# A change to a kernel

A Trainium2 kernel in raw Bass. Each change is traced through the code before it is run; then its result is given, and at the end why.

## The inputs

The reference program's inputs, by name, type and shape:

~~~text
x: float32 [32, 64, 1024]
itok_B_0_15: int32 [32]
L0_cond_weights: float32 [16, 64, 64]
L0_ffn_w: float32 [1024, 1024]
L0_ffn_b: float32 [1024]
L1_cond_weights: float32 [16, 64, 64]
L1_ffn_q_weight: int32 [1024, 1024]
L1_ffn_q_scale: float32 [16384]
L1_ffn_bias: float32 [1024]
L1_ffn_lora_A: float32 [8, 1024]
L1_ffn_lora_B: float32 [1024, 8]
~~~

## The kernel

This version passes the check below. Parts that the changes do not touch are left out, as marked.

~~~python
from contextlib import ExitStack
import numpy as np
import concourse.bass as bass
from concourse import mybir
F32 = mybir.dt.float32
F32R = mybir.dt.float32r
I32 = mybir.dt.int32
ALU = mybir.AluOpType
ACT = mybir.ActivationFunctionType
P = 128
BANK = 512
THRESHOLD = 0.05
LORA_SCALING = 32.0 / 8.0
NF4_LEVELS = [-1.0, -0.6961928009986877, -0.5250730514526367, -0.39491748809814453,
              -0.28444138169288635, -0.18477343022823334, -0.09105003625154495, 0.0,
              0.07958029955625534, 0.16093020141124725, 0.24611230194568634, 0.33791524171829224,
              0.44070982933044434, 0.5626170039176941, 0.7229568362236023, 1.0]
NF4_ZERO = 7
def line_through(a, level_a, b, level_b):
    f = np.float32
    want = (f(level_a), f(level_b))
    def near(v):
        up = down = f(v)
        yield up
        for _ in range(200):
            up, down = np.nextafter(up, f(9)), np.nextafter(down, f(-9))
            yield up
            yield down
# ... lines 29 to 33 left out
def nf4_lines():
    f = np.float32
    lv = [f(x) for x in NF4_LEVELS]
    z = NF4_ZERO
    def first_line(a, b):
        want = abs(lv[a]), abs(lv[b])
        middle = (float(want[1]) - float(want[0])) / (b - a)
        for i in range(-8, 9):
            slope = f(middle + i * float(np.spacing(f(abs(middle)))))
            offset = f(-a * float(slope))
            add = f(float(want[0]) - (a * float(slope) + float(offset)))
            if all(f(f(q * float(slope) + float(offset)) + add) == w for q, w in zip((a, b), want)):
                return (float(slope), float(offset)), float(add)
        raise ValueError("no such line")
    sides = []
    for way in (1, -1):
        line, add = first_line(z + way, z + 2 * way)
        lines = [line]
        for k in (3, 5, 7):
            a, b = z + way * k, z + way * (k + 1)
            lines.append(line_through(a, abs(lv[a]), b, abs(lv[b])) if b >= 0 else (-0.5, 1.0))
        sides.append((lines, add))
    for q in range(16):
        value = []
        for lines, add in sides:
            first, *others = (f(q * float(f(s)) + float(f(o))) for s, o in lines)
            value.append(max(f(first + f(add)), *others, f(0)))
        assert value[0] - value[1] == lv[q], q
    return sides
def build(nc, x, itok, mix0, w0, b0, mix1, q_weight, q_scale, b1, lora_a, lora_b, out):
    B, C, T = x.shape
    NCOND = mix0.shape[0]
    G = q_scale.shape[0] * 64 // T // T * (T // 64)
    R = lora_a.shape[0]
    NT = B * C // P
    KB = T // P
    NH = T // BANK
    HB = KB // NH
    ND = KB * NH
    GH = G // NH
    NL = 4
    NC = NL - 1
    LR = 2
    SP = 3
    QS = 3
    NM = 4
    LAST = 2 * NT - 1
    F = 4
    XS = 4
    WARM = 10
    SB = NT + 4
    NP = (2 * NT - SB) // 2
    assert C * 2 == P and NH == 2 and ND == NT and G == 16 and R == 8
    sides = nf4_lines()
    x_v = x.rearrange("(t s) c f -> t (s c) f", s=2)
    out_v = out.rearrange("(t s) c f -> t (s c) f", s=2)
    w0_v = w0.rearrange("(k p) o -> k p o", p=P)
    q_v = q_weight.rearrange("(h o p) (k i) -> h k p o i", h=NH, p=P, i=P)
    scale_v = q_scale.rearrange("(o p g) -> p o g", p=P, g=G)
    lora_b_v = lora_b.rearrange("(o p) r -> p o r", p=P)
    BOTH = (2, 4, 6)
    SIGNED = tuple(k for k in range(KB) if k not in BOTH)
    ABS = (0, 1, 3, 2, 5, 4, 7, 6)
    B11, B21, B22, B12, T1, T2, T3, T4 = range(8)
    PIECES = [(j + HB * (r // 2), (0, 1, 1, 0)[r]) for j in range(HB) for r in range(4)]
    BLOCK = (B11, B12, B22, B21)
    A12, A11, S1, S2, S3, S4, A22 = range(7)
    PRODUCTS = ((A12, B21, 0), (A11, B11, 1), (S1, T1, 2), (S2, T2, 3), (S3, T3, 0), (S4, B22, 1),
                (A22, T4, 2))
    NPR = len(PRODUCTS)
    U, V = range(2)
    TAKES = ((0, 0, 0), (1, 0, 0), (3, U, None), (2, V, None), (4, 1, 0), (4, 1, 1), (5, 0, 1), (6, 1, 0))
    NTK = len(TAKES)
    SUMS = ((U, 1, 0), (V, 1, 1), (V, 0, 1))
    W_ORDER = (T1, T2, B11, B21, B22, T3, B12)
    NTS = 12
    COMPLETE = ((T1, 3), (T3, 5), (T2, 6), (T4, 10))
    def share(total, m):
        m = min(m, NH * NT - 3)
        whole = 3 * NH * F + 10 * (NH * (NT - F) - 3)
        return total * (3 * min(m, NH * F) + 10 * max(0, m - NH * F)) // whole
    def sums_by(m):
        return NTS * HB * (m - NH * NT) // (NH * (SB - NT))
    def ready_in(d):
        return next(m for m in range(NH * NT) if share(2 * NC * ND, m + 1) >= 2 * NC * (d + 1))
    def turned_in(d):
        return max(NH * F, ready_in(d) + 2)
    def bank_of(q):
        if q >= NH * NT:
            return q % F
        return q % F if q < 2 * F else (q - 2 * F) % 3
    def had_bank(q):
        return max((p for p in range(q) if bank_of(p) == bank_of(q)), default=-1)
    with ExitStack() as ctx:
        def sb(name, shape, dt, until=ctx):
            return until.enter_context(nc.sbuf_tensor(name, shape, dt))
        def ps(name, shape):
            return ctx.enter_context(nc.psum_tensor(name, shape, F32))
        def sem(name):
            return ctx.enter_context(nc.semaphore(name))
        tok = sb("tok", [1, B], I32)
        b_raw = sb("b_raw", [P, KB, R], F32)
        X = sb("X", [P, XS, T], F32)
        hh = sb("hh", [P, 2, KB, P], F32R)
        hl = sb("hl", [P, 2, KB, P], F32R)
        ys = sb("ys", [P, F, BANK], F32)
        col_scale = sb("col_scale", [P, T], F32)
        bias = sb("bias", [P, T], F32)
        bias1 = sb("bias1", [P, T], F32)
        mix = sb("mix", [P, NM, P], F32)
        loraA = sb("loraA", [P, T], F32R)
        loraB = sb("loraB", [P, T], F32R)
        scales = sb("scales", [P, KB, G], F32)
        ident = sb("ident", [P, P], F32)
        ones = sb("ones", [P, P], F32)
        q_raw = sb("q_raw", [P, QS, HB, P], I32)
        side_p = sb("side_p", [P, SP, BANK], F32)
        side_n = sb("side_n", [P, BANK], F32)
        with ExitStack() as first_use:
            T0 = sb("T0", [P, NH, KB, BANK], F32R, first_use)
        W_T4 = sb("W_T4", [P, 2, HB, BANK], F32R)
        side_S1 = sb("side_S1", [P, 2, BANK], F32R)
        plain_sums = sb("plain_sums", [P, NH * KB - 2 * HB - 2, BANK], F32)
        with ExitStack() as first_use:
            x_first = sb("x_first", [P, F, T], F32, first_use)
        W01 = sb("W01", [P, NPR, 2, HB // 2, BANK], F32R)
        with ExitStack() as first_use:
            w_in = sb("w_in", [P, KB, T], F32, first_use)
            h23 = sb("h23", [P, 2, 2, KB, P], F32R, first_use)
            a_in = sb("a_in", [P, T], F32, first_use)
            b_wide = sb("b_wide", [P, KB, P], F32, first_use)
        W23 = sb("W23", [P, NPR, 2, HB // 2, BANK], F32R)
        def w1(part, c, j):
            if c == T4:
                return W_T4[:, part, j, :]
            return (W01, W23)[j // 2][:, W_ORDER.index(c), part, j % 2, :]
        def w_raw(k, n):
            return w_in[:, k, n * BANK:(n + 1) * BANK]
        a_raw = a_in[:, :]
        def high(g):
            if g in (2, 3):
                return h23[:, 0, g - 2, :, :]
            return hh[:, g % 2, :, :]
        def low(g):
            if g in (2, 3):
                return h23[:, 1, g - 2, :, :]
            return hl[:, g % 2, :, :]
        def x_of(g):
            if g < F:
                return x_first[:, g, :]
            return X[:, g % XS, :]
        def half(g, n):
            return x_of(g)[:, n * BANK:(n + 1) * BANK]
        def side(o, part):
            places = {A12: (0, 0), A11: (0, 1), S2: (1, 0), S3: (1, 1)}
            if o in places:
                buf, h = places[o]
                return (hh, hl)[part][:, buf, h * HB:(h + 1) * HB, :]
            if o == S1:
                at = side_S1[:, part, :]
            else:
                at = w1(part, B12, {S4: 0, A22: 2}[o])
            return at.rearrange("p (b c) -> p b c", b=HB)
        def plain(i):
            return plain_sums[:, i, :]
        xT = ps("xT", [P, NH, HB, P])
# ... lines 200 to 202 left out
        wT_flat = acc[:, 3, :]
        def turned(g, h):
            if g in (1, 3):
                return acc[:, 2 + h, :].rearrange("p (b c) -> p b c", b=HB)
            if g >= SB and g % 2:
                return spare[:, h, :].rearrange("p (b c) -> p b c", b=HB)
            return xT[:, h, :, :]
        def turned_flat(g, h):
            return turned(g, h).rearrange("p b c -> p (b c)")
        def flat(h):
            return xT[:, h, :, :].rearrange("p b c -> p (b c)")
# ... lines 214 to 216 left out
        s_spill = [sem(f"s_spill{t}") for t in range(F)]
# ... lines 218 to 232 left out
        s_acc = sem("s_acc")
# ... lines 234 to 256 left out
        s_loraB = sem("s_loraB")
        s_line = sem("s_line")
        s_max = sem("s_max")
        s_lev = sem("s_lev")
        s_wn = sem("s_wn")
        s_wT = sem("s_wT")
        s_Wh = sem("s_Wh")
        s_Wl = sem("s_Wl")
        s_res1 = sem("s_res1")
        s_T = sem("s_T")
        s_Th = sem("s_Th")
        def need(eng, s, v):
            if v > 0:
                eng.wait_ge(s, v)
        def bank_free(eng, q):
            left = had_bank(q)
            if left >= NH * NT:
                eng.wait_ge(s_res1, left - NH * NT + 1)
            elif left >= 0:
                eng.wait_ge(s_ys, left + 1)
        def tile_done(eng, t):
            eng.wait_ge(s_res0, F + t + 1 if t < F else NH * (t + 1))
        def t_plain(c):
            return plain({T1: 1, T3: 3, T2: 4, T4: 5}[c])
        def sum_of(i):
            return ys[:, i, :]
        def arrived(eng, g):
            if g < F:
                eng.wait_ge(s_x0[g], 16)
            else:
                eng.wait_ge(s_xin[g % XS], 16 * (g // XS))
        def left_count(g):
            return 16 * (g // XS + (1 if g >= SB + 2 * (NP - 1) else 0))
        def taken(p, a):
            return NTK * p + a + 1
        def load_condition(eng, g, s):
            table = mix1 if g >= NT else mix0
            c = eng.value_load(tok[0:1, 2 * (g % NT) + s:2 * (g % NT) + s + 1],
                               min_val=0, max_val=NCOND - 1)
            eng.dma_start(mix[s * C:(s + 1) * C, g % NM, s * C:(s + 1) * C],
                          table[bass.ds(c, 1)].rearrange("a c d -> c (a d)")
                          ).then_inc(s_mix[g % NM], 16)
        def load_weights(eng, k, n):
            eng.dma_start(w_raw(k, n), w0_v[k][:, n * BANK:(n + 1) * BANK]).then_inc(s_win[n * KB + k], 16)
        def last_of(tile, n=None):
            return max(a for a in range(NTK) if TAKES[a][1] == tile and TAKES[a][2] is not None
                       and n in (None, TAKES[a][2]))
        block = ctx.enter_context(nc.Block())
        @block.sync
        def _(sp):
            def load_x(g):
                if g < F:
                    sp.dma_start(x_of(g), x_v[g]).then_inc(s_x0[g], 16)
                    return
                if g // XS > 1:
                    sp.wait_ge(s_left[g % XS], left_count(g - XS))
                src = out_v[g - NT] if g >= NT else x_v[g]
                sp.dma_start(x_of(g), src).then_inc(s_xin[g % XS], 16)
            def load_mix(g):
                need(sp, s_xT, NH * (g - NM + 1))
                for s in range(2):
                    load_condition(sp, g, s)
            def load_q(d):
                k, n = PIECES[d]
                need(sp, s_line, 2 * NL * (d - QS + 1))
                sp.dma_start(q_raw[:, d % QS, :, :], q_v[n, k]).then_inc(s_qin[d % QS], 16)
            def spill(t):
                tile_done(sp, t)
                sp.dma_start(out_v[t], x_of(t)).then_inc(s_spill[t] if t < F else s_left[t % XS], 16)
            def store_one(g):
                sp.wait_ge(s_res1, NH * (g - NT + 1))
                sp.dma_start(out_v[g - NT], x_of(g)).then_inc(s_left[g % XS], 16)
            def store(p, tile):
                g = SB + 2 * p + tile
                sp.wait_ge(s_take, taken(p, last_of(tile)))
                sp.dma_start(out_v[g - NT], x_of(g)).then_inc(s_left[g % XS], 16)
            def store_half(p, tile, n):
                g = SB + 2 * p + tile
                sp.wait_ge(s_take, taken(p, last_of(tile, n)))
                sp.dma_start(out_v[g - NT][:, n * BANK:(n + 1) * BANK], half(g, n)
                             ).then_inc(s_left[g % XS], 16)
# ... lines 338 to 409 left out
            for t in range(F):
                sp.wait_ge(s_spill[t], 16)
            for k in range(XS):
                g = max(g for g in range(F, LAST + 1) if g % XS == k)
                sp.wait_ge(s_left[k], left_count(g))
        @block.gpsimd
        def _(pool):
            def add_bias(g):
                arrived(pool, g)
                pool.wait_ge(s_b1 if g >= NT else s_b0, 16)
                pool.wait_ge(s_xT, NH * (g + 1))
                pool.tensor_tensor(x_of(g), x_of(g), (bias1 if g >= NT else bias)[:, :], ALU.add
                                   ).then_inc(s_xb, 1)
            def result_half(q):
                t, n = q % F, q // F
                pool.wait_ge(s_xb, t + 1)
                pool.wait_ge(s_ys, q + 1)
                pool.tensor_tensor(half(t, n), half(t, n), ys[:, t, :], ALU.add).then_inc(s_res0, 1)
            def result(g):
                pool.wait_ge(s_xb, g + 1)
                pool.wait_ge(s_ys, NH * (g + 1))
                at = NH * g % F
                pool.tensor_tensor(x_of(g), x_of(g),
                                   ys[:, at:at + NH, :].rearrange("p a f -> p (a f)"), ALU.add
                                   ).then_inc(s_res0, NH)
            def sums(n, start, stop):
                cols = slice(n * BANK, (n + 1) * BANK)
                for j in range(start, stop):
                    pool.wait_ge(s_abs, n * KB + j + 1)
                    if j == 1:
                        pool.tensor_tensor(col_scale[:, cols], w_raw(ABS[0], n), w_raw(ABS[1], n),
                                           ALU.add).then_inc(s_sum, 1)
                    else:
                        pool.wait_ge(s_sum, n * (KB - 1) + j - 1)
                        pool.tensor_tensor(col_scale[:, cols], col_scale[:, cols],
                                           w_raw(ABS[j], n), ALU.add).then_inc(s_sum, 1)
            def weight(d):
                k, n = PIECES[d]
                lev = side_p[:, d % SP, :]
                pool.wait_ge(s_max, 2 * NC * (d + 1))
                pool.tensor_tensor(lev, lev, side_n[:, :], ALU.subtract).then_inc(s_lev, 1)
                pool.wait_ge(s_lev, d + 1)
                sc = scales[:, n * HB:(n + 1) * HB, 2 * k:2 * k + 2].unsqueeze(3).to_broadcast(
                    [P, HB, 2, P // 2])
                lev4 = lev.rearrange("p (o g i) -> p o g i", o=HB, g=2)
                pool.tensor_tensor(lev4, lev4, sc, ALU.mult).then_inc(s_wn, 1)
            def weights_of(m):
                for d in range(ND):
                    if ready_in(d) == m:
                        weight(d)
            def low_side(p, i):
                o = (S1, S2, S3, S4)[i - 1]
                pool.wait_ge(s_sideh, NPR * p + o + 1)
                pool.tensor_tensor(side(o, 1).rearrange("p b c -> p (b c)"), plain(i),
                                   side(o, 0).rearrange("p b c -> p (b c)").bitcast(F32), ALU.subtract
                                   ).then_inc(s_Sl, 1)
            def add_sum(p, i):
                which, tile, n = SUMS[i]
                pool.wait_ge(s_xb, SB + 2 * p + tile + 1)
                pool.wait_ge(s_take, taken(p, 2 + which))
                t = half(SB + 2 * p + tile, n)
                pool.tensor_tensor(t, t, sum_of(which), ALU.add).then_inc(s_sum2, 1)
            pool.memset(ident[:, :], 0.0).then_inc(s_zero, 1)
            pool.wait_ge(s_zero, 1)
# ... lines 474 to 519 left out
        def _(act):
            def high_x(g, h):
                act.wait_ge(s_xT, NH * g + h + 1)
                if g >= F and h == 0:
                    act.wait_ge(s_acc, F + g - 3 if g < F + 2 else NH * (g - 1))
                act.activation(high(g)[:, h * HB:(h + 1) * HB, :], turned(g, h), ACT.Copy
                               ).then_inc(s_hh, 1)
            def signs(n, k):
                i = n * KB + k
                act.wait_ge(s_win[i], 16)
                need(act, s_T0, i - 1)
                act.activation(spare[:, i % 2, :], w_raw(k, n), ACT.Sign).then_inc(s_sign, 1)
                act.wait_ge(s_sign, n * len(SIGNED) + SIGNED.index(k) + 1)
            def absolute(n, k):
                if k in BOTH:
                    act.wait_ge(s_T0, n * KB + k + 1)
                act.activation(w_raw(k, n), w_raw(k, n), ACT.Abs).then_inc(s_abs, 1)
            def colscale(n):
                act.wait_ge(s_colsum, n + 1)
                act.activation(col_scale[:, n * BANK:(n + 1) * BANK], flat(n), ACT.Copy,
                               scale=1.0 / T).then_inc(s_colscale, 1)
            def lines(start, stop):
                for u in range(start, stop):
                    d, number = divmod(u, 2 * NL)
                    sign, j = divmod(number, NL)
                    slope, offset = sides[sign][0][j]
                    if number == 0:
                        act.wait_ge(s_qin[d % QS], 16 * (d // QS + 1))
                    if j == 0 and sign == 0:
                        need(act, s_wT, d - SP + 1)
                        dst = side_p[:, d % SP, :]
                    elif j == 0:
                        need(act, s_lev, d)
                        dst = side_n[:, :]
                    else:
                        c = NC * sign + j - 1
                        need(act, s_max, 2 * NC * d + c - LR + 1)
                        if d == 0:
                            act.wait_ge(s_T0, NH * KB)
                        dst = spare[:, c % LR, :]
                    act.activation(dst, q_raw[:, d % QS, :, :].rearrange("p o i -> p (o i)"), ACT.Copy,
                                   scale=slope, bias=offset).then_inc(s_line, 1)
            def high_w(d):
                act.wait_ge(s_wT, d + 1)
                if d == 0:
                    act.wait_ge(s_acc, NH * F)
                act.activation(w1(0, BLOCK[d % 4], d // 4), wT_flat, ACT.Copy).then_inc(s_Wh, 1)
            def high_sums(start, stop):
                for u in range(start, stop):
                    j, step = divmod(u, NTS)
                    for c, at in COMPLETE:
                        if step + 1 == at:
                            act.wait_ge(s_T, u + 1)
                            if u + 1 == COMPLETE[0][1]:
                                for t in range(F):
                                    act.wait_ge(s_spill[t], 16)
                            act.activation(w1(0, c, j), t_plain(c), ACT.Copy).then_inc(s_Th, 1)
            def high_A(p, o, h):
                g = SB + 2 * p + (o == A22)
                act.wait_ge(s_xT, NH * g + h + 1)
                if p == 0:
                    act.wait_ge(s_acc, NH * SB if o == A22 else NH * (SB - 1))
                else:
                    act.wait_ge(s_prod, NPR * (p - 1) + o + 1)
                act.activation(side(o, 0), turned(g, h), ACT.Copy).then_inc(s_sideh, 1)
            def copy_A21(p):
                act.wait_ge(s_xT, NH * (SB + 2 * p + 1) + 1)
                if p == 0:
                    act.wait_ge(s_T, NTS * HB)
                else:
                    act.wait_ge(s_S, 4 * p)
                act.activation(plain(0), turned_flat(SB + 2 * p + 1, 0), ACT.Copy).then_inc(s_c21, 1)
            def high_S(p, i):
                o = (S1, S2, S3, S4)[i - 1]
                act.wait_ge(s_S, 4 * p + i)
                if p == 0:
                    act.wait_ge(s_acc, NH * SB)
                else:
                    act.wait_ge(s_prod, NPR * (p - 1) + o + 1)
                act.activation(side(o, 0).rearrange("p b c -> p (b c)"), plain(i), ACT.Copy
                               ).then_inc(s_sideh, 1)
            def copy_product(p):
                act.wait_ge(s_prod, NPR * p + 2)
                if p == 0:
                    act.wait_ge(s_res0, NH * NT)
                else:
                    act.wait_ge(s_take, taken(p - 1, 2))
                act.activation(sum_of(2), acc[:, PRODUCTS[1][2], :], ACT.Copy).then_inc(s_p1, 1)
            def left_A(p):
                high_A(p, A12, 1)
                high_A(p, A11, 0)
            def left_S(p):
                copy_A21(p)
                for i in range(1, 5):
                    high_S(p, i)
                high_A(p, A22, 1)
# ... lines 616 to 651 left out
            colscale(0)
            signs(1, 5)
            absolute(1, 5)
            absolute(1, 4)
            signs(1, 7)
            absolute(1, 7)
            absolute(1, 6)
            act.wait_ge(s_ain, 64)
            act.activation(loraA[:, :], a_raw, ACT.Copy).then_inc(s_ah, 1)
            per = 2 * NL * ND
            for g in range(SB):
                if g == 1:
                    colscale(1)
                if g == 2:
                    for h in range(NH):
                        act.wait_ge(s_bT, h + 1)
                        act.activation(loraB[:, h * BANK:(h + 1) * BANK], flat(h), ACT.Copy
                                       ).then_inc(s_loraB, 1)
                for m in (NH * g, NH * g + 1):
                    for d in range(ND):
                        if turned_in(d) == m - 1:
                            high_w(d)
                    if F <= g < SB - 1 and m % NH == 0:
                        high_x(g + 1, 0)
                        high_x(g + 1, 1)
                    elif m == NH * SB - 2:
                        left_A(0)
                    if g < NT:
                        lines(share(per, m), share(per, m + 1))
                    else:
                        high_sums(sums_by(m), sums_by(m + 1))
                    if m == NH * F - 2:
                        high_x(F, 0)
                        high_x(F, 1)
            left_S(0)
            for p in range(NP):
                copy_product(p)
                if p + 1 < NP:
                    left_A(p + 1)
                    left_S(p + 1)
        @block.vector
        def _(dve):
            def low_x(g, h):
                dve.wait_ge(s_hh, NH * g + h + 1)
                blocks = slice(h * HB, (h + 1) * HB)
                dve.tensor_tensor(low(g)[:, blocks, :], turned(g, h),
                                  high(g)[:, blocks, :].bitcast(F32), ALU.subtract
                                  ).then_inc(s_hl, 1)
            def ternary(n, k):
                i = n * KB + k
                if k in SIGNED:
                    dve.wait_ge(s_abs, n * KB + ABS.index(k) + 1)
                else:
                    dve.wait_ge(s_win[i], 16)
                    need(dve, s_T0, i - 1)
                    dve.tensor_scalar(spare[:, i % 2, :], w_raw(k, n), -THRESHOLD, None, ALU.is_le
                                      ).then_inc(s_neg, 1)
                    dve.wait_ge(s_neg, n * len(BOTH) + BOTH.index(k) + 1)
                dve.scalar_tensor_tensor(T0[:, n, k, :], w_raw(k, n), THRESHOLD, spare[:, i % 2, :],
                                         ALU.is_ge, ALU.mult if k in SIGNED else ALU.subtract
                                         ).then_inc(s_T0, 1)
            def leave_y(q):
                n = q // F if q < 2 * F else q % NH
                dve.wait_ge(s_acc, q + 1)
                if q >= NH * NT:
                    g = q // NH
# ... lines 718 to 723 left out
                dve.tensor_tensor(ys[:, q % F, :], acc[:, bank_of(q), :],
                                  col_scale[:, n * BANK:(n + 1) * BANK], ALU.mult).then_inc(s_ys, 1)
            def maxima(start, stop):
                for v in range(start, stop):
                    d, c = divmod(v, 2 * NC)
                    sign, j = divmod(c, NC)
                    dst = side_n[:, :] if sign else side_p[:, d % SP, :]
                    dve.wait_ge(s_line, 2 * NL * d + NL * sign + j + 2)
                    if j > 0:
                        dve.wait_ge(s_max, v)
                    if j == 0:
                        ins = dve.scalar_tensor_tensor(dst, dst, sides[sign][1], spare[:, c % LR, :],
                                                       ALU.add, ALU.max)
                    elif j == 1:
                        ins = dve.scalar_tensor_tensor(dst, dst, 0.0, spare[:, c % LR, :],
                                                       ALU.max, ALU.max)
                    else:
                        ins = dve.tensor_tensor(dst, dst, spare[:, c % LR, :], ALU.max)
                    ins.then_inc(s_max, 1)
            def low_w(d):
                at = (BLOCK[d % 4], d // 4)
                dve.wait_ge(s_Wh, d + 1)
                dve.tensor_tensor(w1(1, *at), wT_flat, w1(0, *at).bitcast(F32), ALU.subtract
                                  ).then_inc(s_Wl, 1)
            def sums_of_blocks(start, stop):
                for u in range(start, stop):
                    j, step = divmod(u, NTS)
                    def block(c, part):
                        return w1(part, c, j).bitcast(F32)
                    def combine(out, a, b, op, after):
                        dve.wait_ge(s_T, NTS * j + after) if j or after else None
                        dve.tensor_tensor(out, a, b, op).then_inc(s_T, 1)
                    def low_part(c):
                        dve.wait_ge(s_Th, 4 * j + 1 + [i for i, _ in COMPLETE].index(c))
                        dve.tensor_tensor(w1(1, c, j), t_plain(c), block(c, 0), ALU.subtract
                                          ).then_inc(s_T, 1)
                    if step == 0:
                        dve.wait_ge(s_Wl, 4 * (j + 1))
                        dve.wait_ge(s_acc, NH * NT)
                        combine(plain(0), block(B12, 0), block(B12, 1), ALU.add, 0)
                    elif step == 1:
                        combine(plain(1), plain(0), block(B11, 0), ALU.subtract, 1)
                    elif step == 2:
                        combine(plain(1), plain(1), block(B11, 1), ALU.subtract, 2)
                    elif step == 3:
                        combine(plain(2), block(B22, 0), block(B22, 1), ALU.add, 0)
                    elif step == 4:
                        combine(plain(3), plain(2), plain(0), ALU.subtract, 4)
                    elif step == 5:
                        combine(plain(4), plain(2), plain(1), ALU.subtract, 4)
                    elif step == 6:
                        low_part(T1)
                    elif step == 7:
                        combine(plain(5), block(B21, 0), plain(4), ALU.subtract, 6)
                    elif step == 8:
                        low_part(T3)
                    elif step == 9:
                        combine(plain(5), plain(5), block(B21, 1), ALU.add, 8)
                    elif step == 10:
                        low_part(T2)
                    else:
                        low_part(T4)
            def low_A(p, o, h):
                g = SB + 2 * p + (o == A22)
                dve.wait_ge(s_sideh, NPR * p + o + 1)
                dve.tensor_tensor(side(o, 1), turned(g, h), side(o, 0).bitcast(F32), ALU.subtract
                                  ).then_inc(s_Al, 1)
            def sum_S(p, i):
                g = SB + 2 * p
                if p > 0:
                    dve.wait_ge(s_Sl, 4 * (p - 1) + i)
                if i == 1:
                    dve.wait_ge(s_c21, p + 1)
                    dve.wait_ge(s_xT, NH * (g + 2))
                    ins = dve.tensor_tensor(plain(1), turned_flat(g + 1, 1), plain(0), ALU.add)
                if i == 2:
                    dve.wait_ge(s_S, 4 * p + 1)
                    ins = dve.tensor_tensor(plain(2), plain(1), turned_flat(g, 0), ALU.subtract)
                if i == 3:
                    ins = dve.tensor_tensor(plain(3), turned_flat(g, 0), plain(0), ALU.subtract)
                if i == 4:
                    dve.wait_ge(s_S, 4 * p + 2)
                    ins = dve.tensor_tensor(plain(4), turned_flat(g, 1), plain(2), ALU.subtract)
                ins.then_inc(s_S, 1)
            def take(p, a):
                i, tile, n = TAKES[a]
                dve.wait_ge(s_prod, NPR * p + i + 1)
                bank = acc[:, PRODUCTS[i][2], :]
                if i == 1:
# ... lines 813 to 830 left out
                t = half(SB + 2 * p + tile, n)
                dve.tensor_tensor(t, t, bank, ALU.add).then_inc(s_take, 1)
            for where, value in ((mix[:, :, :], 0.0), (b_wide[:, :, :], 0.0), (ones[:, :], 1.0),
                                 (a_raw, 0.0)):
# ... lines 835 to 865 left out
            for c in (32, 96):
                dve.tensor_tensor(b_wide[:, :, c:c + R], b_raw[:, :, :], b_wide[:, :, 0:R],
                                  ALU.subtract).then_inc(s_b4, 1)
            dve.wait_ge(s_ah, 1)
            dve.tensor_tensor(loraA[64:P, :], a_raw[64:P, :], loraA[64:P, :].bitcast(F32),
                              ALU.subtract).then_inc(s_al, 1)
            leave_y(2)
            per = 2 * NC * ND
            for g in range(SB):
                for m in (NH * g, NH * g + 1):
                    if g >= F:
                        leave_y(m - 1)
                    for d in range(ND):
                        if turned_in(d) == m - 1:
                            low_w(d)
                    if F <= g < SB - 1 and m % NH == 0:
                        low_x(g + 1, 0)
                        low_x(g + 1, 1)
                    elif m == NH * SB - 2:
                        low_A(0, A12, 1)
                        low_A(0, A11, 0)
                    if g < NT:
                        maxima(share(per, m), share(per, m + 1))
                    else:
                        sums_of_blocks(sums_by(m), sums_by(m + 1))
                    if m == NH * SB - 1:
                        for i in range(1, 5):
                            sum_S(0, i)
                    if m == NH * F - 2:
                        low_x(F, 0)
                        low_x(F, 1)
                    if g < F and m % NH == 0:
                        leave_y(F - 1 + g)
            leave_y(NH * SB - 1)
            low_A(0, A22, 1)
            for p in range(NP):
                for a in range(NTK):
                    take(p, a)
                    if p + 1 < NP and a == 5:
                        low_A(p + 1, A12, 1)
                        low_A(p + 1, A11, 0)
                    if p + 1 < NP and a == 6:
                        for i in range(1, 5):
                            sum_S(p + 1, i)
# ... lines 910 to 912 left out
        def _(pe):
            def mixed(g):
# ... lines 915 to 922 left out
                elif g == SB + 1:
                    pe.wait_ge(s_max, 2 * NC * ND)
                elif g > SB + 1:
                    p = (g - SB) // 2 - 1
# ... lines 927 to 933 left out
            def first(g, n, h):
# ... lines 935 to 945 left out
                if h == 1:
                    mm.then_inc(s_acc, 1)
            def main(g, n):
                q = NH * g + n
# ... lines 950 to 952 left out
                for k in range(KB):
                    if g < NT:
                        terms = [(high(g), T0[:, n, k, :]), (low(g), T0[:, n, k, :])]
                    else:
                        if g == NT:
                            pe.wait_ge(s_Wl, PIECES.index((k, n)) + 1)
                        c = ((B11, B12), (B21, B22))[k // HB][n]
                        wh, wl = w1(0, c, k % HB), w1(1, c, k % HB)
                        terms = [(high(g), wh), (low(g), wh), (high(g), wl)]
                    for j, (a, b) in enumerate(terms):
                        mm = pe.matmul(acc[:, bank_of(q), :], a[:, k, :], b,
                                       start=(k == 0 and j == 0),
                                       stop=(k == KB - 1 and j == len(terms) - 1))
                mm.then_inc(s_acc, 1)
            def left_ready(p, o):
                if o in (A12, A11, A22):
                    pe.wait_ge(s_Al, 3 * p + {A12: 1, A11: 2, A22: 3}[o])
                else:
                    pe.wait_ge(s_Sl, 4 * p + {S1: 1, S2: 2, S3: 3, S4: 4}[o])
            def right_ready(c):
                if c in (T1, T2, T3, T4):
                    pe.wait_ge(s_T, NTS * (HB - 1) + {T1: 7, T3: 9, T2: 11, T4: 12}[c])
            def bank_left(p, i):
                bank = PRODUCTS[i][2]
                had = [k for k in range(NPR) if PRODUCTS[k][2] == bank]
                before = [k for k in had if k < i]
                if before:
                    pe.wait_ge(s_take, taken(p, max(a for a in range(NTK) if TAKES[a][0] == before[-1])))
                elif p > 0:
                    pe.wait_ge(s_take, taken(p - 1, max(a for a in range(NTK) if TAKES[a][0] == had[-1])))
                else:
                    q = max(q for q in range(NH * SB) if bank_of(q) == bank)
                    pe.wait_ge(s_res1, q - NH * NT + 1)
            def product(p, i):
# ... lines 987 to 998 left out
            def column_sums(n):
                pe.wait_ge(s_sum, (n + 1) * (KB - 1))
                pe.wait_ge(s_fill, 3)
                pe.wait_ge(s_hl, NH * 3)
                pe.matmul(flat(n), ones[:, :], col_scale[:, n * BANK:(n + 1) * BANK],
                          start=True, stop=True).then_inc(s_colsum, 1)
            def turn_b():
                pe.wait_ge(s_ident, 1)
                pe.wait_ge(s_b4, 5)
                pe.wait_ge(s_colscale, NH)
                for o in range(KB):
                    mm = pe.transpose(xT[:, o // HB, o % HB, :], b_wide[:, o, :], ident[:, :])
                    if o % HB == HB - 1:
                        mm.then_inc(s_bT, 1)
            def turn_w(d):
                k, n = PIECES[d]
                pe.wait_ge(s_wn, d + 1)
                pe.wait_ge(s_ys, NH * F)
                need(pe, s_Wl, d)
                for j in range(HB):
                    pe.matmul(wT[:, j, :], side_p[:, d % SP, j * P:(j + 1) * P], ident[:, :],
                              is_transpose=True, start=(j == 0), stop=False)
                pe.matmul(wT_flat, loraA[:, k * P:(k + 1) * P], loraB[:, n * BANK:(n + 1) * BANK],
                          start=False, stop=True).then_inc(s_wT, 1)
            pe.wait_ge(s_ident, 1)
            for _ in range(WARM):
                pe.matmul(acc[:, 0, 0:P], ident[:, :], ident[:, :], start=True, stop=True)
            mixed(0)
            mixed(1)
# ... lines 1028 to 1064 left out
def kernel(**inputs):
# ... lines 1066 to 1073 left out
    for name in names:
        a = _np.ascontiguousarray(inputs[name])
        arrays[f"in_{name}"] = a
        args.append(nc.dram_tensor(f"in_{name}", a.shape, _mybir.dt.from_np(a.dtype),
                                   kind="ExternalInput").ap())
    shape = arrays["in_x"].shape
    args.append(nc.dram_tensor("out_0", shape, _mybir.dt.float32, kind="ExternalOutput").ap())
# ... lines 1081 to 1084 left out
~~~

## The check

Each version is built for the chip and then run in the instruction-level simulator with its race detector on. The run must end, and the outputs must be finite and agree with the reference within bounds. A version can fail by a data race, a semaphore race, a deadlock, NaN or inf, wrong values, a read of memory that it has not written, or a refusal by the build. The simulator fills memory that was never written with NaN and refuses most reads of bytes that still belong to an earlier tile.

## Change 1, to the kernel above

~~~diff
--- before.py
+++ after.py
@@ -81,7 +81,7 @@
     F = 4
     XS = 4
     WARM = 10
-    SB = NT + 4
+    SB = NT + 2
     NP = (2 * NT - SB) // 2
     assert C * 2 == P and NH == 2 and ND == NT and G == 16 and R == 8
     sides = nf4_lines()
@@ -105,15 +105,16 @@
     TAKES = ((0, 0, 0), (1, 0, 0), (3, U, None), (2, V, None), (4, 1, 0), (4, 1, 1), (5, 0, 1), (6, 1, 0))
     NTK = len(TAKES)
     SUMS = ((U, 1, 0), (V, 1, 1), (V, 0, 1))
-    W_ORDER = (T1, T2, B11, B21, B22, T3, B12)
-    NTS = 12
-    COMPLETE = ((T1, 3), (T3, 5), (T2, 6), (T4, 10))
+    W_ORDER = [(B11, 1), (B12, 1), (B21, 1), (B22, 1), (B11, 0), (B12, 0), (B21, 0), (B22, 0),
+               (T1, 0), (T1, 1), (T2, 0), (T2, 1), (T3, 0), (T3, 1)]
+    NTS = 6
+    SUMS_BY = (0, 8, 15, 21, NTS * HB + 1)
     def share(total, m):
         m = min(m, NH * NT - 3)
         whole = 3 * NH * F + 10 * (NH * (NT - F) - 3)
         return total * (3 * min(m, NH * F) + 10 * max(0, m - NH * F)) // whole
     def sums_by(m):
-        return NTS * HB * (m - NH * NT) // (NH * (SB - NT))
+        return SUMS_BY[m - NH * NT]
     def ready_in(d):
         return next(m for m in range(NH * NT) if share(2 * NC * ND, m + 1) >= 2 * NC * (d + 1))
     def turned_in(d):
@@ -151,22 +152,28 @@
         side_n = sb("side_n", [P, BANK], F32)
         with ExitStack() as first_use:
             T0 = sb("T0", [P, NH, KB, BANK], F32R, first_use)
+        with ExitStack() as second_use:
+            W_T4_sums = sb("W_T4_sums", [P, 2, HB, BANK], F32, second_use)
         W_T4 = sb("W_T4", [P, 2, HB, BANK], F32R)
         side_S1 = sb("side_S1", [P, 2, BANK], F32R)
         plain_sums = sb("plain_sums", [P, NH * KB - 2 * HB - 2, BANK], F32)
         with ExitStack() as first_use:
             x_first = sb("x_first", [P, F, T], F32, first_use)
-        W01 = sb("W01", [P, NPR, 2, HB // 2, BANK], F32R)
+        with ExitStack() as second_use:
+            W01_sums = sb("W01_sums", [P, 2 * NPR, 2, BANK], F32, second_use)
+        W01 = sb("W01", [P, 2 * NPR, 2, BANK], F32R)
         with ExitStack() as first_use:
             w_in = sb("w_in", [P, KB, T], F32, first_use)
             h23 = sb("h23", [P, 2, 2, KB, P], F32R, first_use)
             a_in = sb("a_in", [P, T], F32, first_use)
             b_wide = sb("b_wide", [P, KB, P], F32, first_use)
-        W23 = sb("W23", [P, NPR, 2, HB // 2, BANK], F32R)
+        with ExitStack() as second_use:
+            W23_sums = sb("W23_sums", [P, 2 * NPR, 2, BANK], F32, second_use)
+        W23 = sb("W23", [P, 2 * NPR, 2, BANK], F32R)
         def w1(part, c, j):
             if c == T4:
                 return W_T4[:, part, j, :]
-            return (W01, W23)[j // 2][:, W_ORDER.index(c), part, j % 2, :]
+            return (W01, W23)[j // 2][:, W_ORDER.index((c, j % 2)), part, :]
         def w_raw(k, n):
             return w_in[:, k, n * BANK:(n + 1) * BANK]
         a_raw = a_in[:, :]
@@ -263,8 +270,16 @@
         s_Wh = sem("s_Wh")
         s_Wl = sem("s_Wl")
         s_res1 = sem("s_res1")
-        s_T = sem("s_T")
-        s_Th = sem("s_Th")
+        s_asis = sem("s_asis")
+        s_T13 = sem("s_T13")
+        s_T13h = sem("s_T13h")
+        s_T13l = sem("s_T13l")
+        s_T2 = sem("s_T2")
+        s_T2h = sem("s_T2h")
+        s_T2l = sem("s_T2l")
+        s_T4 = sem("s_T4")
+        s_T4h = sem("s_T4h")
+        s_T4l = sem("s_T4l")
         def need(eng, s, v):
             if v > 0:
                 eng.wait_ge(s, v)
@@ -276,8 +291,10 @@
                 eng.wait_ge(s_ys, left + 1)
         def tile_done(eng, t):
             eng.wait_ge(s_res0, F + t + 1 if t < F else NH * (t + 1))
-        def t_plain(c):
-            return plain({T1: 1, T3: 3, T2: 4, T4: 5}[c])
+        def as_is(c, j):
+            if c == T4:
+                return W_T4_sums[:, 1, j, :]
+            return (W01_sums, W23_sums)[j // 2][:, W_ORDER.index((c, j % 2)), 1, :]
         def sum_of(i):
             return ys[:, i, :]
         def arrived(eng, g):
@@ -563,17 +580,26 @@
                 act.wait_ge(s_wT, d + 1)
                 if d == 0:
                     act.wait_ge(s_acc, NH * F)
+                if d == 4:
+                    for t in range(F):
+                        act.wait_ge(s_spill[t], 16)
                 act.activation(w1(0, BLOCK[d % 4], d // 4), wT_flat, ACT.Copy).then_inc(s_Wh, 1)
-            def high_sums(start, stop):
-                for u in range(start, stop):
-                    j, step = divmod(u, NTS)
-                    for c, at in COMPLETE:
-                        if step + 1 == at:
-                            act.wait_ge(s_T, u + 1)
-                            if u + 1 == COMPLETE[0][1]:
-                                for t in range(F):
-                                    act.wait_ge(s_spill[t], 16)
-                            act.activation(w1(0, c, j), t_plain(c), ACT.Copy).then_inc(s_Th, 1)
+            def keep_block(d):
+                j, r = divmod(d, 4)
+                act.wait_ge(s_wT, d + 1)
+                act.activation(as_is((T2, T3)[r], j), wT_flat, ACT.Copy).then_inc(s_asis, 1)
+            def high_T13(d):
+                j, r = divmod(d, 4)
+                act.wait_ge(s_T13, 2 * j + r)
+                act.activation(w1(0, (T1, T3)[r - 1], j), wT_flat, ACT.Copy).then_inc(s_T13h, 1)
+            def high_T24(u):
+                j, step = divmod(u, NTS)
+                if step == 1:
+                    act.wait_ge(s_T2, 2 * (j + 1))
+                    act.activation(w1(0, T2, j), as_is(T2, j), ACT.Copy).then_inc(s_T2h, 1)
+                elif step == 5:
+                    act.wait_ge(s_T4, 2 * (j + 1))
+                    act.activation(w1(0, T4, j), as_is(T4, j), ACT.Copy).then_inc(s_T4h, 1)
             def high_A(p, o, h):
                 g = SB + 2 * p + (o == A22)
                 act.wait_ge(s_xT, NH * g + h + 1)
@@ -585,7 +611,7 @@
             def copy_A21(p):
                 act.wait_ge(s_xT, NH * (SB + 2 * p + 1) + 1)
                 if p == 0:
-                    act.wait_ge(s_T, NTS * HB)
+                    act.wait_ge(s_acc, NH * NT)
                 else:
                     act.wait_ge(s_S, 4 * p)
                 act.activation(plain(0), turned_flat(SB + 2 * p + 1, 0), ACT.Copy).then_inc(s_c21, 1)
@@ -670,16 +696,22 @@
                 for m in (NH * g, NH * g + 1):
                     for d in range(ND):
                         if turned_in(d) == m - 1:
+                            if d % 4 < 2:
+                                keep_block(d)
                             high_w(d)
                     if F <= g < SB - 1 and m % NH == 0:
                         high_x(g + 1, 0)
                         high_x(g + 1, 1)
                     elif m == NH * SB - 2:
                         left_A(0)
+                    for d in range(ND):
+                        if turned_in(d) == m - 1 and d % 4 in (1, 2):
+                            high_T13(d)
                     if g < NT:
                         lines(share(per, m), share(per, m + 1))
                     else:
-                        high_sums(sums_by(m), sums_by(m + 1))
+                        for u in range(sums_by(m), sums_by(m + 1)):
+                            high_T24(u)
                     if m == NH * F - 2:
                         high_x(F, 0)
                         high_x(F, 1)
@@ -745,44 +777,49 @@
                 dve.wait_ge(s_Wh, d + 1)
                 dve.tensor_tensor(w1(1, *at), wT_flat, w1(0, *at).bitcast(F32), ALU.subtract
                                   ).then_inc(s_Wl, 1)
-            def sums_of_blocks(start, stop):
-                for u in range(start, stop):
-                    j, step = divmod(u, NTS)
-                    def block(c, part):
-                        return w1(part, c, j).bitcast(F32)
-                    def combine(out, a, b, op, after):
-                        dve.wait_ge(s_T, NTS * j + after) if j or after else None
-                        dve.tensor_tensor(out, a, b, op).then_inc(s_T, 1)
-                    def low_part(c):
-                        dve.wait_ge(s_Th, 4 * j + 1 + [i for i, _ in COMPLETE].index(c))
-                        dve.tensor_tensor(w1(1, c, j), t_plain(c), block(c, 0), ALU.subtract
-                                          ).then_inc(s_T, 1)
-                    if step == 0:
-                        dve.wait_ge(s_Wl, 4 * (j + 1))
-                        dve.wait_ge(s_acc, NH * NT)
-                        combine(plain(0), block(B12, 0), block(B12, 1), ALU.add, 0)
-                    elif step == 1:
-                        combine(plain(1), plain(0), block(B11, 0), ALU.subtract, 1)
-                    elif step == 2:
-                        combine(plain(1), plain(1), block(B11, 1), ALU.subtract, 2)
-                    elif step == 3:
-                        combine(plain(2), block(B22, 0), block(B22, 1), ALU.add, 0)
-                    elif step == 4:
-                        combine(plain(3), plain(2), plain(0), ALU.subtract, 4)
-                    elif step == 5:
-                        combine(plain(4), plain(2), plain(1), ALU.subtract, 4)
-                    elif step == 6:
-                        low_part(T1)
-                    elif step == 7:
-                        combine(plain(5), block(B21, 0), plain(4), ALU.subtract, 6)
-                    elif step == 8:
-                        low_part(T3)
-                    elif step == 9:
-                        combine(plain(5), plain(5), block(B21, 1), ALU.add, 8)
-                    elif step == 10:
-                        low_part(T2)
-                    else:
-                        low_part(T4)
+            def sum_T13(d):
+                j, r = divmod(d, 4)
+                dve.wait_ge(s_asis, 2 * (j + 1))
+                dve.tensor_tensor(wT_flat, wT_flat, as_is((T2, T3)[r - 1], j), ALU.subtract
+                                  ).then_inc(s_T13, 1)
+            def low_T13(d):
+                j, r = divmod(d, 4)
+                c = (T1, T3)[r - 1]
+                dve.wait_ge(s_T13h, 2 * j + r)
+                dve.tensor_tensor(w1(1, c, j), wT_flat, w1(0, c, j).bitcast(F32), ALU.subtract
+                                  ).then_inc(s_T13l, 1)
+            def low_T4(j):
+                dve.wait_ge(s_T4h, j + 1)
+                dve.tensor_tensor(w1(1, T4, j), as_is(T4, j), w1(0, T4, j).bitcast(F32), ALU.subtract
+                                  ).then_inc(s_T4l, 1)
+            def sum_T24(u):
+                j, step = divmod(u, NTS)
+                if u == NTS * HB:
+                    low_T4(HB - 1)
+                elif step == 0:
+                    dve.wait_ge(s_T13l, 2 * (j + 1))
+                    dve.tensor_tensor(as_is(T2, j), as_is(T2, j), w1(0, T3, j).bitcast(F32), ALU.add
+                                      ).then_inc(s_T2, 1)
+                elif step == 1:
+                    dve.wait_ge(s_T2, 2 * j + 1)
+                    dve.tensor_tensor(as_is(T2, j), as_is(T2, j), w1(1, T3, j).bitcast(F32), ALU.add
+                                      ).then_inc(s_T2, 1)
+                elif step == 2 and j > 0:
+                    low_T4(j - 1)
+                elif step == 3:
+                    dve.wait_ge(s_T2, 2 * (j + 1))
+                    dve.wait_ge(s_Wl, 4 * (j + 1))
+                    dve.wait_ge(s_acc, NH * NT)
+                    dve.tensor_tensor(as_is(T4, j), w1(0, B21, j).bitcast(F32), as_is(T2, j), ALU.subtract
+                                      ).then_inc(s_T4, 1)
+                elif step == 4:
+                    dve.wait_ge(s_T2h, j + 1)
+                    dve.tensor_tensor(w1(1, T2, j), as_is(T2, j), w1(0, T2, j).bitcast(F32), ALU.subtract
+                                      ).then_inc(s_T2l, 1)
+                elif step == 5:
+                    dve.wait_ge(s_T4, 2 * j + 1)
+                    dve.tensor_tensor(as_is(T4, j), as_is(T4, j), w1(1, B21, j).bitcast(F32), ALU.add
+                                      ).then_inc(s_T4, 1)
             def low_A(p, o, h):
                 g = SB + 2 * p + (o == A22)
                 dve.wait_ge(s_sideh, NPR * p + o + 1)
@@ -878,16 +915,22 @@
                     for d in range(ND):
                         if turned_in(d) == m - 1:
                             low_w(d)
+                            if d % 4 in (1, 2):
+                                sum_T13(d)
                     if F <= g < SB - 1 and m % NH == 0:
                         low_x(g + 1, 0)
                         low_x(g + 1, 1)
                     elif m == NH * SB - 2:
                         low_A(0, A12, 1)
                         low_A(0, A11, 0)
+                    for d in range(ND):
+                        if turned_in(d) == m - 1 and d % 4 in (1, 2):
+                            low_T13(d)
                     if g < NT:
                         maxima(share(per, m), share(per, m + 1))
                     else:
-                        sums_of_blocks(sums_by(m), sums_by(m + 1))
+                        for u in range(sums_by(m), sums_by(m + 1)):
+                            sum_T24(u)
                     if m == NH * SB - 1:
                         for i in range(1, 5):
                             sum_S(0, i)
@@ -970,8 +1013,12 @@
                 else:
                     pe.wait_ge(s_Sl, 4 * p + {S1: 1, S2: 2, S3: 3, S4: 4}[o])
             def right_ready(c):
-                if c in (T1, T2, T3, T4):
-                    pe.wait_ge(s_T, NTS * (HB - 1) + {T1: 7, T3: 9, T2: 11, T4: 12}[c])
+                if c in (T1, T3):
+                    pe.wait_ge(s_T13l, 2 * HB)
+                elif c == T2:
+                    pe.wait_ge(s_T2l, HB)
+                elif c == T4:
+                    pe.wait_ge(s_T4l, HB)
             def bank_left(p, i):
                 bank = PRODUCTS[i][2]
                 had = [k for k in range(NPR) if PRODUCTS[k][2] == bank]
@@ -1015,6 +1062,8 @@
                 pe.wait_ge(s_wn, d + 1)
                 pe.wait_ge(s_ys, NH * F)
                 need(pe, s_Wl, d)
+                if d % 4 in (2, 3):
+                    pe.wait_ge(s_T13l, 2 * (d // 4) + d % 4 - 1)
                 for j in range(HB):
                     pe.matmul(wT[:, j, :], side_p[:, d % SP, j * P:(j + 1) * P], ident[:, :],
                               is_transpose=True, start=(j == 0), stop=False)
~~~

### Trace

1. Hunks in order.
   - `SB` goes from NT+4 to NT+2.
   - `W_ORDER` becomes 14 (block, j%2) slots. `NTS` becomes 6, `SUMS_BY` replaces the formula, and `COMPLETE` goes.
   - F32 tensors `W_T4_sums`, `W01_sums`, `W23_sums` are added at the addresses of `W_T4`, `W01`, `W23`. The latter two are reshaped and `w1` is reindexed.
   - `s_T`, `s_Th` give way to ten semaphores. `as_is` replaces `t_plain`.
   - ACT: spill waits move to `high_w(4)`; `keep_block`, `high_T13`, `high_T24` are new; `copy_A21` waits on `s_acc`.
   - DVE: `sum_T13` writes PSUM bank 3 in place; `low_T13`, `low_T4`, `sum_T24` are new.
   - PE: `right_ready` and `turn_w` get new waits.

2. Sizes. HB = 4, KB = 8 and T = 1024, so ND = NT = 16, SB = 18, NP = 7. `W01` is 14·2·512·4 = 56 KiB, as 7·2·2·512·4 was. Each `_sums` tensor is popped before its twin is allocated, so it adds no bytes. Eight more semaphores are made; the Trainium skill's overview page gives 256 per core, and the total in use is not printed.

3. The algebra. PIECES for r = 0..3 gives B11, B12, B22, B21. `keep_block` puts B11 in `as_is(T2)` and B12 in `as_is(T3)`. `sum_T13` at r=1 makes B12−B11 = T1, and at r=2 makes B22−B12 = T3. Steps 0 and 1 make B11+T3 = B22−T1, the old T2. Steps 3 and 5 make B21−T2 = T4. These match the removed formulas.

4. Which old bytes lie under the new slots? A slot is 4 KiB.
   - `x_first` (16 KiB) covers W01 slots 0..3, the B blocks of j=1, first written by `high_w(4)`. Its `if d == 4:` loop waits all four `s_spill`. `keep_block(4)` comes before that wait but writes slot 11, outside `x_first`.
   - W23 slots 0..7 cover `w_in`, 8..11 cover `h23`, 12 is `a_in`, 13 is `b_wide`. All are written from d=8, after `high_w(0)` waited `s_acc` 8 (tiles 0..3 done) and after ACT passed `s_bT` and `colscale(1)`. The old B12 slots also covered `a_in` and `b_wide` from d=9. DVE's `a_raw` read ends with `s_al`; any wait on it by PE is unprinted.
   - `W_T4_sums` lies over T0. Its first write, step 3, follows `dve.wait_ge(s_acc, NH * NT)`, so T0's matmuls are finished.

5. Does bank 3 stay ordered? Take j=0.
   - `keep_block(0)` and `high_w(0)` read on ACT, a strict FIFO by the skill's PSUM page; `low_w(0)` waits `s_Wh`, and `turn_w(1)` waits `s_Wl` 1.
   - For d=1, `sum_T13` waits `s_asis` 2, while `low_w(1)` already waited for ACT's other read. `high_T13(1)` waits `s_T13` 1, and `low_T13(1)` waits `s_T13h` 1, which also separates DVE's write from its own read.
   - `turn_w(2)` waits `s_T13l` 2·0+2−1 = 1 and `turn_w(3)` waits 2. `turn_w(4)` waits `s_Wl` 4, which follows turn 3.
   - Last trip: `turn_w(14)` waits 7 and `turn_w(15)` waits 8.
   - Main q=35 (35%4 = 3) takes bank 3, whose `bank_free` sees only q=7. But g=16 waits `s_Wl` up to 16, hence everything above.

6. Operand legality. `sum_T13` has one PSUM input, one SBUF input and a 4-byte PSUM output, which the PSUM page allows VectorE. Other sums start on partition 0 in SBUF. The in-place `low_T13` write over `as_is(T3)` (same bytes as part 1) comes after its only B12 reader, `sum_T13(4j+2)`.

7. The step loop. `SUMS_BY` is indexed m−32 = 0..4, giving u ranges 0–7, 8–14, 15–20, 21–24. Outside callers, if any, are not printed. u=24 is caught first as `low_T4(3)`; on ACT its step is 0 and does nothing.
   - j=0: step 0 waits `s_T13l` 2; step 1 waits `s_T2` 1; ACT waits `s_T2` 2; step 3 waits `s_T2` 2 and `s_Wl` 4; step 4 waits `s_T2h` 1 and overwrites `as_is(T2)` after step 3 has read it; step 5 waits `s_T4` 1; ACT waits `s_T4` 2; u=8 runs `low_T4(0)` on `s_T4h` 1.
   - j=3: step 5 (u=23) waits `s_T4` 7, ACT waits 8, u=24 waits `s_T4h` 4. PE's `T4` asks `s_T4l` 4, `T2` asks `s_T2l` 4, `T1` and `T3` ask `s_T13l` 8. Counts meet exactly.
   - No cycle appears: each DVE wait on ACT is for an action of a lower u, each ACT wait on a DVE action of its own u.

8. Changing SB. At m=34 `left_A(0)` waits `s_acc` 34, when tile 16 has left buffer 0. `high_S` and A22 wait 36. `bank_left` for p=0 finds q=32..35, hence `s_res1` 1..4. B12 is no product operand, so S4 and A22 may overlay it after 36. `left_count` moves at g=30, and 18+2·7 = 32 covers all tiles. `plain(0)` has lost its earlier readers, so `s_acc` 32 in `copy_A21` suffices; DVE's `plain(1..4)` follow step 3's same wait.

9. Can the earlier waits stall? Pieces complete so that `turned_in` is 8, 10, 11, 13, 14, 16, 17, 19, 20, 22, 23, 25, 26, 28, 29, 30, all distinct.
   - ACT now waits for the spills at m=15. They need `s_res0` 8, from `s_ys` 8, which `leave_y(7)` supplies at m=8. SP's order is not printed; if it keeps up with tile loading it suffices.
   - `turn_w(15)`, due at m=30, needs `low_T13(14)`. DVE runs that at m=30 after `low_x(16, ...)`, which needs `s_xT` of tile 16. If PE issued `mixed(16)` after `turn_w(15)`, a cycle would form. `turn_w(3)` at 13 needs the same of tile 7 at m=12. PE's loop (lines 1028 to 1064) is not printed, so this is not decided. Main(16) starts at m=32 and ACT expects the transposes by m=30, which makes an earlier `mixed` likely.
   - r=1 to r=2 pairs (10, 11) are lighter: `low_T13(1)` at m=11 needs `s_acc` 11 and no new transposes.

10. Weighing. Printed lines give no fault: slots, counts and overlays agree. The riskiest access is the in-place DVE write of bank 3, closed by `pe.wait_ge(s_T13l, 2 * (d // 4) + d % 4 - 1)`. What remains is a deadlock through the unprinted PE or SP order. A pass is the forecast.

Verdict before the run: it passes the check (chance of passing: 75 in 100).

### Result

The version deadlocked.

~~~text
DeadlockException: Deadlock detected!
simulate(): machine quiescent with 12 timeline(s) still parked — deadlock:
  Core 0: ACT waits for DVE, DVE waits for ACT.
  Core 0: ACT is stuck at I-1762 (Activation, kernel.py:594): s_T13 (Sem185) is 0 and must be >= 1. DVE I-2489 (TensorTensor, kernel.py:783) would add 1, but comes 4 instructions after I-2481, where DVE is stuck; 7 more instructions would add to it.
  Core 0: DVE is stuck at I-2481 (TensorScalarPtr, kernel.py:767): s_line (Sem176) is 29 and must be >= 30. ACT I-1764 (Activation, kernel.py:577) would add 1, but comes 1 instruction after I-1762, where ACT is stuck; 98 more instructions would add to it.
  Core 0: SP is stuck at I-332 (DMACopy, kernel.py:339): s_line (Sem176) is 29 and must be >= 32. ACT I-1764 (Activation, kernel.py:577) would add 1, but comes 1 instruction after I-1762, where ACT is stuck; 98 mor
~~~

## Trying a fix

Step 9 does not trace this cycle. ACT is in `high_T13(1)`, since `turned_in(1)` is 10, at m=11, before `lines(29, 35)`; it needs `s_T13` 1. DVE's `sum_T13(1)` is also at m=11, behind `maxima(18, 22)` of m=10. There v=21 gives d=3, sign=1, j=0, so it waits `s_line` 24+4+0+2 = 30, while ACT has issued 29. SP's wait for 32 only follows; its text is cut. The added `high_T13` call before `lines` sets this off. The other r=1 and r=2 pieces, at m=12, 17, 18, 23, 24, 29 and 30, need no line beyond the share then issued. A repair must issue the lines first. But line 34 waits `s_max` 24, above DVE's 22 before m=11's maxima, so moving ACT alone would deadlock at `low_T13(1)`. Both calls must follow their paced work.

~~~diff
--- before.py
+++ after.py
@@ -705,7 +705,4 @@
                     elif m == NH * SB - 2:
                         left_A(0)
-                    for d in range(ND):
-                        if turned_in(d) == m - 1 and d % 4 in (1, 2):
-                            high_T13(d)
                     if g < NT:
                         lines(share(per, m), share(per, m + 1))
@@ -713,4 +710,7 @@
                         for u in range(sums_by(m), sums_by(m + 1)):
                             high_T24(u)
+                    for d in range(ND):
+                        if turned_in(d) == m - 1 and d % 4 in (1, 2):
+                            high_T13(d)
                     if m == NH * F - 2:
                         high_x(F, 0)
@@ -924,7 +924,4 @@
                         low_A(0, A12, 1)
                         low_A(0, A11, 0)
-                    for d in range(ND):
-                        if turned_in(d) == m - 1 and d % 4 in (1, 2):
-                            low_T13(d)
                     if g < NT:
                         maxima(share(per, m), share(per, m + 1))
@@ -932,4 +929,7 @@
                         for u in range(sums_by(m), sums_by(m + 1)):
                             sum_T24(u)
+                    for d in range(ND):
+                        if turned_in(d) == m - 1 and d % 4 in (1, 2):
+                            low_T13(d)
                     if m == NH * SB - 1:
                         for i in range(1, 5):
~~~

Line 30 now precedes ACT's wait, and `sum_T13(1)` still precedes m=11's maxima. The new risk is `low_T13(d)` behind maxima that need lines ACT issues only after the next `high_w`. At m=11, 17 and 23 those maxima ask 35, 67 and 100 lines, exactly what ACT has issued; at m=29 there are none. No count or byte changes. The left-out PE order, `mixed(16)` against `turn_w(15)`, could still hide a second deadlock, but a pass is likelier. Chance of passing: 77 in 100.

The patched version passed the check.

The run confirms that the reordering ends the cycle and that no second deadlock hid behind it; the patched version was not run on a chip. It cures the fault and keeps the whole change. "A repair must issue the lines first" and "Both calls must follow their paced work" are too strong: by the printed counts, issuing one more line at m=10, or leaving v=21 to m=11 behind `low_T13(1)`, would also serve. What it gives up is an early release of bank 3: `turn_w(2)` now waits behind m=11's maxima. Neither hunk was run alone.

## Why change 1 failed

The rule comes from the code: each engine issues its waits in program order, so a new wait of ACT on DVE also waits for all that DVE has ahead of the increment. The uneven shares also stand in the passing kernel. There ACT reached the missing line through `high_w(1)`, which does not need v=21, the maximum of m=10 that waits for that line. The skill's overview page gives each engine its own stream joined only by semaphores, so a chip would hang too (not run).

The trace in hindsight. Step 5's "`high_T13(1)` waits `s_T13` 1" is true and orders bank 3, but the trace did not ask there what DVE must finish before that increment. Step 9 came close: it said `low_T13(1)` at m=11 "needs `s_acc` 11 and no new transposes", leaving out `maxima` of m=10, which stands ahead of `sum_T13(1)` on DVE. Step 7's "No cycle appears" covered only the steps u, not the piece rounds. Step 10's "Printed lines give no fault" is false, and so is its claim that only a deadlock through the unprinted PE or SP order remained: every ACT and DVE line of this cycle is printed, `share` included.

The `turned_in` list in step 9 recounts correctly. Its suspected PE cycle around `turn_w(15)` is not what the message shows; the patched version leaves the PE lines alone, still runs `low_T13(14)` after `low_x(16, ...)`, and passed in the simulator.

To carry over. When a change adds a wait of one engine on another's work, list what each must finish first, with all that may still be open from earlier rounds, and compare the rounded shares number by number where one engine feeds the other.
